# A change to a kernel

A Trainium2 kernel in raw Bass. Each change is traced through the code before it is run; then its result is given, and at the end why.

## The inputs

The reference program's inputs, by name, type and shape:

~~~text
L0_attn_x: float32 [16, 512, 256]
L0_attn_ln1_g: float32 [256]
L0_attn_ln1_b: float32 [256]
L0_attn_ln2_g: float32 [256]
L0_attn_ln2_b: float32 [256]
L0_attn_W_qkv: float32 [256, 768]
L0_attn_W_O: float32 [256, 256]
L0_attn_b_O: float32 [256]
L0_attn_W_ug: float32 [256, 384]
L0_attn_b_ug: float32 [384]
L0_attn_B_w: float32 [256, 128]
L0_attn_A: float32 [128]
L0_attn_C_w: float32 [128, 256]
L0_attn_mlp_W1: float32 [256, 1024]
L0_attn_mlp_b1: float32 [1024]
L0_attn_mlp_W2: float32 [1024, 256]
L0_attn_mlp_b2: float32 [256]
L0_ffn_gate_w: float32 [256, 8]
L0_ffn_dense_1_w: float32 [8, 1024, 256]
L0_ffn_dense_1_b: float32 [8, 1024]
L0_ffn_dense_2_w: float32 [8, 256, 512]
L0_ffn_dense_2_b: float32 [8, 256]
L0_c: float32 [16, 256]
L0_wmod: float32 [256, 1536]
~~~

## The kernel

This version passes the check below. Parts that the changes do not touch are left out, as marked.

~~~python
import math
from contextlib import ExitStack
import concourse.bass as bass
from concourse import mybir
ALU = mybir.AluOpType
ACT = mybir.ActivationFunctionType
AX = mybir.AxisListType
F32 = mybir.dt.float32
F16 = mybir.dt.float16
BF16 = mybir.dt.bfloat16
I32 = mybir.dt.int32
U32 = mybir.dt.uint32
P = 128
D = 256
KD = D // P
L = 512
TT = L // P
WIN = 64
NW = L // WIN
H = 16
DH = D // H
PAIRS = H // 2
# ... lines 23 to 38 left out
        self.sem, self.per = sem, per
    def at(self, i, n):
        return max(i * self.per + n, 0) if isinstance(i, int) else i * self.per + n
# ... lines 42 to 48 left out
    def counter(self, name, per=1):
        return Counter(self.ctx.enter_context(self.nc.semaphore(self.phase + name)), per)
# ... lines 51 to 84 left out
    pe.matmul(out, lhs[0], rhs[1], start=False, stop=False)
    return pe.matmul(out, lhs[1], rhs[0], start=False, stop=stop)
class Startup:
    def __init__(self, nc, ctx, din, w, scratch, out, n_rows, banks):
        self.din, self.w, self.scratch, self.out, self.n_rows, self.pm = din, w, scratch, out, n_rows, banks
        self.NB = din["cT"].shape[2]
        self.jobs = [
            (w["qk"], din["Wqk"], None), (w["v"], din["Wv"], None), (w["drive"], din["Bw"], din["Wu"]),
            (w["g"], din["Wg"], None), (w["o"], din["WO"], None), (w["c"], din["Cw"], None),
            (w["w1"], din["W1"], None), (w["w2"], din["W2"], None), (w["gate"], din["gate_w"], None),
        ]
        self.rows = [(w["bg3"], din["b_g"]), (w["bo3"], din["b_O"]), (w["b23"], din["mlp_b2"])]
        m = Memory(nc, ctx, "setup_")
        self.stage = [m.sb(f"stage{j}", [P, dst[0].shape[1], dst[0].shape[2]]) for j, (dst, _, _) in enumerate(self.jobs)]
        self.added = m.sb("added", [P, KD, S])
        self.wmod = m.sb("wmod", [P, KD, 6 * D])
        self.cT = m.sb("cT", [P, KD, self.NB])
        self.th = m.sb("th", [P, KD, self.NB])
        self.sc = m.sb("sc", [P, KD, self.NB])
        self.mod = m.sb("mod", [self.NB, 6 * D])
        self.sgn = m.sb("sgn", [self.NB, D])
        self.neg = m.sb("neg", [self.NB, D])
        self.maskg = m.sb("maskg", [P, 2, 4])
        self.blank = m.sb("blank", [P, BLANK, 2])
        self.zeros = m.sb("zeros", [P, ROWS // P, 2 * D])
        self.brow = m.sb("brow", [1, 3, D])
        self.parts = m.sb("parts", [1, 3, 3, D], BF16)
        self.c_in = m.counter("c_in")
        self.b_in = m.counter("b_in")
        self.v_in = m.counter("v_in")
        self.c_made = m.counter("c_made")
        self.mod_mm = m.counter("mod_mm")
        self.mod_sb = m.counter("mod_sb")
        self.mod_out = m.counter("mod_out")
# ... lines 119 to 125 stand in the diff
        self.bparts = m.counter("bparts")
        self.bsplit = m.counter("bsplit")
        self.blanked = m.counter("blanked")
        self.blank_out = m.counter("blank_out")
        self.job_in = [m.counter(f"job_in{j}") for j in range(5)]
        self.group = [0, 1, 2, 3, 3, 3, 4, 4, 4]
        self.mod_in = [m.counter(f"mod_in{n}") for n in range(3)]
    def arrived(self, eng, j):
        eng.wait_ge(self.job_in[self.group[j]].sem, (16, 16, 32, 48, 48)[self.group[j]])
    def load_modulation(self, act):
        act.dma_start(self.cT[:], self.din["cT"]).then_inc(self.c_in.sem, 16)
        src = self.din["wmod"].rearrange("(k p) n -> p k n", p=P)
        for n in range(3):
            act.dma_start(self.wmod[:, :, n * 512:(n + 1) * 512], src[:, :, n * 512:(n + 1) * 512]
                          ).then_inc(self.mod_in[n].sem, 16)
    def load_job(self, sp, j):
        _, src, plus = self.jobs[j]
        sp.dma_start(self.stage[j][:], src.rearrange("(k p) n -> p k n", p=P)).then_inc(self.job_in[self.group[j]].sem, 16)
        if plus is not None:
            sp.dma_start(self.added[:], plus.rearrange("(k p) n -> p k n", p=P)).then_inc(self.job_in[self.group[j]].sem, 16)
    def load_vectors(self, sp):
        w, din = self.w, self.din
        for dst, src in ((w["g1"], din["ln1_g"]), (w["b1"], din["ln1_b"]), (w["bu"], din["b_u"]), (w["A"], din["A"]),
                         (w["g2"], din["ln2_g"]), (w["b2"], din["ln2_b"]), (w["mb1"], din["mlp_b1"])):
            sp.dma_start(dst[:], src).then_inc(self.v_in.sem, 16)
        for j, (_, b) in enumerate(self.rows):
            sp.dma_start(self.brow[:, j, :], b.rearrange("(a n) -> a n", a=1)).then_inc(self.b_in.sem, 16)
    def store_shift_and_scale(self, sp):
        sp.wait_ge(self.mod_sb.sem, 2)
        sp.dma_start(self.scratch["mod"][:, 0:2 * D], self.mod[:, 0:2 * D]).then_inc(self.mod_out.sem, 16)
    def store_rest(self, sp):
        sp.wait_ge(self.mod_sb.sem, 13)
        sp.dma_start(self.scratch["mod"][:, 2 * D:], self.mod[:, 2 * D:]).then_inc(self.mod_out.sem, 16)
# ... lines 159 to 163 left out
    def copy_constants(self, sp):
        sp.wait_ge(self.bparts.sem, 1)
        for name in ("twoI", "maskq", "pick"):
            sp.dma_start(self.w[name][WIN:P], self.w[name][0:WIN]).then_inc(self.b_in.sem, 16)
# ... lines 168 to 178 left out
    def high_part(self, act, j):
# ... lines 180 to 184 left out
        act.copy(dst[0][:], self.stage[j][:]).then_inc(self.high.sem, 1)
# ... lines 186 to 189 left out
    def modulation(self, pe):
        pe.wait_ge(self.c_made.sem, 3)
        for n in range(3):
            pe.wait_ge(self.mod_in[n].sem, 16)
            for k in range(KD):
                last = pe.matmul(self.pm[n][0:self.NB, :], self.sc[:, k, :], self.wmod[:, k, n * 512:(n + 1) * 512],
                                 start=(k == 0), stop=(k == KD - 1))
            last.then_inc(self.mod_mm.sem, 1)
    def silu(self, dve):
        dve.wait_ge(self.c_made.sem, 1)
        dve.scalar_tensor_tensor(out=self.sc[:], in0=self.th[:], scalar=1.0, in1=self.cT[:], op0=ALU.add,
                                 op1=ALU.mult).then_inc(self.c_made.sem, 1)
        dve.wait_ge(self.c_made.sem, 2)
        dve.tensor_scalar(self.sc[:], self.sc[:], 0.5, None, ALU.mult).then_inc(self.c_made.sem, 1)
    def copy_modulation(self, dve, n):
        dve.wait_ge(self.mod_mm.sem, n + 1)
        dve.tensor_copy(self.mod[:, n * 512:(n + 1) * 512], self.pm[n][0:self.NB, :]).then_inc(self.mod_sb.sem, 1)
    def raise_scale(self, dve, half, done):
        scale_ = self.mod[:, (3 * half + 1) * D:(3 * half + 2) * D]
        dve.wait_ge(self.mod_sb.sem, done)
        dve.tensor_scalar(scale_, scale_, 1.0, None, ALU.add).then_inc(self.mod_sb.sem, 1)
    def floor_gate(self, dve, half, done):
        gate_ = self.mod[:, (3 * half + 2) * D:(3 * half + 3) * D]
        dve.wait_ge(self.mod_sb.sem, done)
        dve.tensor_scalar(self.sgn[:], gate_, 0.0, 2.0, ALU.is_ge, ALU.mult).then_inc(self.mod_sb.sem, 1)
        dve.tensor_scalar(self.neg[:], gate_, -1.0, None, ALU.mult).then_inc(self.mod_sb.sem, 1)
        dve.wait_ge(self.mod_sb.sem, done + 2)
        dve.scalar_tensor_tensor(out=gate_, in0=self.neg[:], scalar=0.25, in1=gate_, op0=ALU.max,
                                 op1=ALU.max).then_inc(self.mod_sb.sem, 1)
        dve.wait_ge(self.mod_sb.sem, done + 3)
        dve.scalar_tensor_tensor(out=gate_, in0=self.sgn[:], scalar=-1.0, in1=gate_, op0=ALU.add,
                                 op1=ALU.mult).then_inc(self.mod_sb.sem, 1)
    def first_modulation(self, dve):
        self.copy_modulation(dve, 0)
        self.raise_scale(dve, 0, 1)
    def other_modulation(self, dve):
        self.floor_gate(dve, 0, 4)
        self.raise_scale(dve, 1, 8)
        self.floor_gate(dve, 1, 9)
    def add_drive(self, dve):
        src = self.stage[2]
# ... lines 231 to 237 stand in the diff
        for part in range(2):
            dve.tensor_scalar(self.w["nc"][part][:], self.w["c"][part][:], -1.0, None, ALU.mult
                              ).then_inc(self.shaped.sem, 1)
    def split_rows(self, pool):
        pool.wait_ge(self.b_in.sem, 48)
        for q in range(3):
            pool.tensor_copy(self.parts[:, :, q, :], self.brow[:]).then_inc(self.bparts.sem, 1)
            pool.wait_ge(self.bparts.sem, 2 * q + 1)
            if q < 2:
                pool.tensor_tensor(self.brow[:], self.brow[:], self.parts[:, :, q, :], ALU.subtract
                                   ).then_inc(self.bparts.sem, 1)
                pool.wait_ge(self.bparts.sem, 2 * q + 2)
    def constants(self, pool):
        n = 0
        def step(ins):
            nonlocal n
            n += 1
            ins.then_inc(self.filled.sem, 1)
            pool.wait_ge(self.filled.sem, n)
        step(pool.memset(self.w["identf"][:], 1.0))
        step(pool.affine_select(out=self.w["identf"][:], in_=self.w["identf"][:], compare_op=ALU.is_equal, fill=0.0,
                                base=0, pattern=[[-1, P]], channel_multiplier=1))
        for name in ("identb", "identh"):
            step(pool.tensor_copy(self.w[name][:], self.w["identf"][:]))
        pool.sem_inc(self.made.sem, 1)
        step(pool.memset(self.maskg[:], 1.0))
        for par in range(2):
            v = self.maskg[:, par, :]
            step(pool.affine_select(out=v, in_=v, compare_op=ALU.is_ge, fill=0.0, base=-DH * par,
# ... lines 267 to 273 stand in the diff
            step(pool.memset(self.w[name][:], 0.0))
        step(pool.tensor_copy(self.w["twoI"][0:WIN, 0:WIN], self.w["identf"][0:WIN, 0:WIN]))
        step(pool.tensor_copy(self.w["twoI"][0:WIN, WIN:P], self.w["identf"][0:WIN, 0:WIN]))
        for var in range(2):
            v = self.w["maskq"][0:WIN, var, :, :]
            step(pool.affine_select(out=v, in_=v, compare_op=ALU.is_gt, fill=MASKED, base=0,
                                    pattern=[[0, 4], [1, P]], channel_multiplier=-1))
            step(pool.affine_select(out=v, in_=v, compare_op=ALU.is_ge, fill=MASKED, base=WIN,
                                    pattern=[[0, 4], [-1, P]], channel_multiplier=1))
            if var == 1:
                step(pool.affine_select(out=v, in_=v, compare_op=ALU.is_ge, fill=MASKED, base=-WIN,
                                        pattern=[[0, 4], [1, P]], channel_multiplier=0))
        step(pool.memset(self.w["pick"][:], -1.0))
        step(pool.affine_select(out=self.w["pick"][:], in_=self.w["pick"][:], compare_op=ALU.is_equal, fill=0.0,
                                base=0, pattern=[[-1, 4], [0, P]], channel_multiplier=1))
        step(pool.memset(self.w["before"][:], 1.0))
        step(pool.affine_select(out=self.w["before"][:], in_=self.w["before"][:], compare_op=ALU.is_gt, fill=0.0,
                                base=0, pattern=[[1, P]], channel_multiplier=-1))
        step(pool.memset(self.w["ones"][:], 1.0))
        for name in ("xTh", "xTl"):
            step(pool.memset(self.w[name][:, :, 0:WIN], 0.0))
        step(pool.memset(self.w["Kz"][:].bitcast(F32), 0.0))
        step(pool.memset(self.w["mx"][:], 0.0))
        step(pool.memset(self.w["halfone"][:], 0.0))
        for a in range(2):
            step(pool.memset(self.w["halfone"][:, a, DH * a:DH * a + DH], 1.0))
        step(pool.memset(self.w["V"][:], 0.0))
        pool.sem_inc(self.made.sem, 1)
    def blanks(self, pool):
        pool.memset(self.zeros[:], 0.0).then_inc(self.blanked.sem, 1)
        pool.memset(self.blank[:], 0.0).then_inc(self.blanked.sem, 1)
        pool.wait_ge(self.blanked.sem, 2)
        pool.iota(self.blank[:, :, 0:1].bitcast(I32), pattern=[[0, BLANK // ROWS], [1, ROWS]], base=self.n_rows,
                  channel_multiplier=0).then_inc(self.blanked.sem, 1)
def mixer(nc, din, w, keep, scratch, out, NB):
    with ExitStack() as ctx:
        m = Memory(nc, ctx, "mixer_")
        x = m.sb("x", [P, TT, D])
        shsc = m.sb("shsc", [P, 2, D])
        nrm, x1 = keep["nrm"], keep["x1"]
        h = m.sb("h", [P, TT, D])
        hres = m.sb("hres", [P, TT, D])
        stats = m.sb("stats", [P, 2 * TT, 6])
        mv = m.sb("mv", [P, 2 * TT, 2])
        ve = m.sb("ve", [P, 2 * TT])
        rs = m.sb("rs", [P, 2 * TT])
        nt = m.sb("nt", [P, 2 * TT])
        off = m.sb("off", [P, TT])
        xTf = m.sb("xTf", [P, KD, L])
        Qh = m.sb("Qh", [P, 2, NW, 2, WIN], F16)
        Ql = m.sb("Ql", [P, 2, NW, 2, WIN], F16)
        xTh, xTl, V, mx = (w[n] for n in ("xTh", "xTl", "V", "mx"))
        Kt = m.sb("Kt", [P, 2, 2, L], F16)
        Kz = w["Kz"]
        drv = m.sb("drv", [P, L])
        st = m.sb("st", [P, L])
        sth = m.sb("sth", [P, L], F16)
        stl = m.sb("stl", [P, L], F16)
        prob = m.sb("prob", [P, 2, PAIRS * P])
        rden = m.sb("rden", [P, 2, KD, WIN])
        on = m.sb("on", [P, 2, KD, WIN])
        oTh = m.sb("oTh", [P, 2, L], F16)
        oTl = m.sb("oTl", [P, 2, L], F16)
        mix = m.sb("mix", [P, TT, D])
        sc = m.ps("sc", [P, 4, 512])
        pj = m.ps("pj", [P, 2, 512])
        pv = m.ps("pv", [P, 512])
        pm = m.ps("pm", [P, 512])
        maxT = pm[:, 0:P // 2].bitcast(BF16)
# ... lines 343 to 350 stand in the diff
        s_moments = m.counter("s_moments", 16)
        x1_moments = m.counter("x1_moments", 8)
        n1_sb = m.counter("n1_sb", TT)
        n1_out, x1_out, n1_in = keep["n1_out"], keep["x1_out"], keep["n1_in"]
        s_seed = m.counter("s_seed", 2 * SEED)
        s_rstd = m.counter("s_rstd", 2 * NEWTON + SHIFT)
        s_norm0 = m.counter("s_norm0", 4)
        s_h = m.counter("s_h", 2)
        s_norm1 = m.counter("s_norm1", 4)
        h_kept = m.counter("h_kept", 16)
        xT_mm = m.counter("xT_mm", 2)
        xT_f = m.counter("xT_f", 2)
        xT_hi = m.counter("xT_hi", 2)
        xT_lo = m.counter("xT_lo", 2)
        q_mm = m.counter("q_mm", 2)
        q_hi = m.counter("q_hi", 4)
        q_lo = m.counter("q_lo", 4)
        k_mm = m.counter("k_mm", 2)
# ... lines 369 to 376 stand in the diff
        st_hi = m.counter("st_hi", 1)
        st_lo = m.counter("st_lo", 1)
        q_scores = m.counter("q_scores", 2 * NW)
        maxed = m.counter("maxed", NW)
        maxT_mm = m.counter("maxT_mm", NW)
        maxT_sb = m.counter("maxT_sb", NW)
        k_scores = m.counter("k_scores", NW)
        exped = m.counter("exped", NW)
        pv_mm = m.counter("pv_mm", NW)
        recip = m.counter("recip", NW)
        o_norm = m.counter("o_norm", NW)
        oT_hi = m.counter("oT_hi", NW)
        oT_lo = m.counter("oT_lo", NW)
        gate_mm = m.counter("gate_mm", 2)
        out_mm = m.counter("out_mm", TT)
        gate_sb = m.counter("gate_sb", 2)
        gated = m.counter("gated", TT)
        mixed = m.counter("mixed", TT)
        x1_sb = m.counter("x1_sb", TT)
        gate_out = m.counter("gate_out", 16 * TT)
        h_first = m.counter("h_first")
        start = Startup(nc, ctx, din, w, scratch, out, NB * L, [pm[:], pv[:], sc[:, 3, :]])
        block = ctx.enter_context(nc.Block(no_gpsimd_drain=True))
        pvT = [bank[:, 0:2 * KD * WIN].rearrange("p (v g q) -> p v g q", v=2, g=KD) for bank in (pv, pj[:, 1, :])]
        steps = range(NW + 3)
        NORMS = {2: (5, 6), 3: (7,), NW: (8,)}
        def by_window(ap):
            return ap.rearrange("p (n q) -> p n q", n=NW)
        def loop(eng, body):
            body(0, False)
            with eng.Fori(1, NB - 1) as b:
                body(b, False)
            body(NB - 1, True)
        @block.sync
        def _(sp):
            def load(b):
                load_x(b)
                load_modulation(b)
            def load_tile(b, t):
                sp.dma_start(x[:, t, :], din["x"][bass.ds(b, 1), t * P:(t + 1) * P, :].rearrange(
                    "a p d -> (a p) d")).then_inc(x_in.sem, 16)
            def load_x(b):
                for t in range(TT):
                    load_tile(b, t)
# ... lines 421 to 426 stand in the diff
            def body(b, more):
                sp.wait_ge(k_lo.sem, k_lo.at(b, 2))
                for j in range(4):
                    r = slice(32 * j, 32 * j + 32)
                    sp.dma_start(Kz[r, j % 2, :, :, WIN:], Kt[r, :, :, :]).then_inc(k_spread.sem, 16)
                if isinstance(b, int) and b == 0:
                    start.store_bias_rows(sp)
# ... lines 434 to 439 stand in the diff
                    start.store_blanks(sp)
                gate = scratch["mod"][bass.ds(b, 1), 5 * D:6 * D].to_broadcast([P, D])
                for n, (part, t) in enumerate((("gate", 0), ("gate", 1), ("x", 0), ("gate", 2), ("x", 1), ("gate", 3),
                                               ("x", 2), ("x", 3))):
                    if more and n == 0:
# ... lines 445 to 450 stand in the diff
                    elif more:
                        load_tile(b + 2, t)
                    if n > 5 and not (isinstance(b, int) and b == 0):
                        sp.wait_ge(n1_sb.sem, n1_sb.at(b - 1, 2 * n - 10))
                        store_n1(b - 1, 2 * n - 12)
                if more:
                    load_modulation(b + 2)
                sp.wait_ge(x1_sb.sem, x1_sb.at(b, TT))
                sp.dma_start(scratch["x1"][bass.ds(b, 1), :, :].rearrange("a (t p) d -> p (a t) d", p=P),
                             x1[:]).then_inc(x1_out.sem, 16)
            load_x(0)
            start.load_job(sp, 0)
            start.load_vectors(sp)
            for j in range(1, len(start.jobs)):
                start.load_job(sp, j)
            start.store_shift_and_scale(sp)
            sp.wait_ge(start.mod_out.sem, 16)
            load_modulation(0)
            sp.wait_ge(s_norm0.sem, 4)
            sp.wait_ge(s_h.sem, 2)
            load(1)
            start.copy_constants(sp)
            body(0, True)
            with sp.Fori(1, NB - 2) as b:
                body(b, True)
            body(NB - 2, False)
            sp.wait_ge(xT_mm.sem, 2 * NB)
            sp.wait_ge(n1_out.sem, n1_out.at(NB - 2, 0))
            sp.dma_start(nrm[:], scratch["n1"][0, :, :].rearrange("(t p) d -> p t d", p=P)).then_inc(n1_in.sem, 16)
            body(NB - 1, False)
            sp.wait_ge(start.blank_out.sem, 48)
            sp.wait_ge(start.v_in.sem, 16 * 7)
            sp.wait_ge(gate_out.sem, 16 * TT * NB)
        @block.tensor
        def _(pe):
            def transpose_x(b):
                pe.wait_ge(s_norm1.sem, s_norm1.at(b, 4))
                pe.wait_ge(maxed.sem, maxed.at(b, 0))
                for k in range(KD):
                    for t in range(TT):
                        last = pe.transpose(x_bank[k][:, t * P:(t + 1) * P], nrm[:, t, k * P:(k + 1) * P],
                                            w["identf"][:])
                    last.then_inc(xT_mm.sem, 1)
            def columns(out, weight, c, done):
                for k in range(KD):
                    last = hi_lo_products(pe, out, [a[:, k, c:c + P] for a in weight],
                                          [a[:, k, WIN:] for a in (xTh, xTl)], k == 0, k == KD - 1)
# ... lines 498 to 504 stand in the diff
                                              [a[:, k, :] for a in w["v"]], k == 0, k == KD - 1)
                last.then_inc(v_mm.sem, 1)
            def made_once(b, *made):
                if isinstance(b, int) and b == 0:
                    for sig, count in made:
                        pe.wait_ge(sig.sem, count)
            def project_keys(b):
                made_once(b, (start.made, 2), (start.low, 3))
                pe.wait_ge(xT_lo.sem, xT_lo.at(b, 2))
                for c in range(2):
                    columns(k_bank[c], w["qk"], (2 + c) * P, k_mm)
            def project(b):
                pe.wait_ge(gate_sb.sem, gate_sb.at(b, 0))
                for c in range(2):
                    columns(q_bank[c], w["qk"], c * P, q_mm)
                pe.wait_ge(mixed.sem, mixed.at(b, -1))
# ... lines 521 to 529 stand in the diff
                return a[half_rows(h), c, n, :, :].rearrange("p a q -> p (a q)")
            def scores_by_query(b, n):
                var = 1 if n == 0 else 0
                if n == 0:
                    pe.wait_ge(q_lo.sem, q_lo.at(b, 4))
                else:
                    pe.wait_ge(maxed.sem, maxed.at(b, n))
                for h in range(2):
                    r = half_rows(h)
                    pe.matmul(sc[:, h, :], w["twoI"][r, :], w["maskq"][r, var, :, :], start=True, stop=False)
                for c in range(2):
                    for j in range(2):
                        for h in range(2):
                            at = (2 * c + j) * P
                            last = pe.matmul(sc[:, h, at:at + P], queries(Qh, h, c, n),
                                             Kz[half_rows(h), j, 0, c, WIN * n:WIN * n + P], start=False,
                                             stop=(c + j == 2))
                            if c + j == 2:
                                last.then_inc(q_scores.sem, 1)
            def scores_by_key(b, n):
                pe.wait_ge(maxT_sb.sem, maxT_sb.at(b, n + 1))
                if n > 0:
                    pe.wait_ge(exped.sem, exped.at(b, n))
                var = 1 if n == 0 else 0
                for h in range(2):
                    r = half_rows(h)
                    pe.matmul(sc[:, 2 + h, :], w["maskq"][r, var, 0, :],
                              w["twoI"][r, :].unsqueeze(1).to_broadcast([WIN, 4, P]), start=True, stop=False)
                for c in range(2):
                    for j in range(2):
                        at = (2 * c + j) * P
                        keys = slice(WIN * n, WIN * n + P)
                        for h in range(2):
                            r = half_rows(h)
                            pe.matmul(sc[:, 2 + h, at:at + P], w["pick"][r, 2 * c + j, :], w["shift"][r, n % 2, :],
                                      start=False, stop=False)
                        for i, q in ((0, Qh), (0, Ql), (1, Qh)):
                            for h in range(2):
                                last = pe.matmul(sc[:, 2 + h, at:at + P], Kz[half_rows(h), j, i, c, keys],
                                                 queries(q, h, c, n), start=False, stop=(c + j == 2 and i == 1))
# ... lines 570 to 575 stand in the diff
                    pe.wait_ge(o_norm.sem, o_norm.at(b, n - 1))
                for g in range(KD):
                    for a in range(2):
                        for j in range(4):
                            at = (j // 2 * 4 + g * 2 + j % 2) * P + WIN * a
                            r = slice(2 * DH * j, 2 * DH * j + 2 * DH)
                            pe.matmul(pvT[n % 2][r, 0, g, :], V[:, n, 4 * g + j, a, :], prob[:, n % 2, at:at + WIN],
                                      start=(a == 0), stop=(a == 1))
                heads = prob[:, n % 2, :].rearrange("p (h g j a q) -> p h j a g q", h=2, g=KD, j=2, a=2)
                for a in range(2):
                    for j in range(4):
                        r = slice(2 * DH * j, 2 * DH * j + 2 * DH)
                        last = pe.matmul(pvT[n % 2][r, 1, :, :], w["halfone"][:, a, :], heads[:, j // 2, j % 2, a, :, :],
# ... lines 589 to 595 stand in the diff
                        hi_lo_products(pe, out, [a[:, k, tok:tok + P] for a in (xTh, xTl)],
                                       [a[:, k, :] for a in w["g"]], k == 0, False)
                    last = pe.matmul(out, w["ones"][:], w["bg3"][:], start=False, stop=True)
                last.then_inc(gate_mm.sem, 1)
            def outputs(b, t):
                pe.wait_ge(oT_lo.sem, oT_lo.at(b, 2 * t + 2))
                if t == 0:
                    pe.wait_ge(st_lo.sem, st_lo.at(b, 1))
                    pe.wait_ge(maxT_sb.sem, maxT_sb.at(b, NW))
                elif t == 1:
                    pe.wait_ge(exped.sem, exped.at(b, NW))
                elif t == 3:
                    pe.wait_ge(o_norm.sem, o_norm.at(b, NW))
                tok = slice(t * P, (t + 1) * P)
                att, y = out_bank[t][:, 0:D], out_bank[t][:, D:]
                hi_lo_products(pe, y, [sth[:, tok], stl[:, tok]], [a[:, 0, :] for a in w["c"]], True, True)
                for par in range(2):
                    hi_lo_products(pe, att, [a[:, par, tok] for a in (oTh, oTl)],
                                   [a[:, par, :] for a in w["o"]], par == 0, False)
                hi_lo_products(pe, att, [sth[:, tok], stl[:, tok]], [a[:, 0, :] for a in w["nc"]], False, False)
                pe.matmul(att, w["ones"][:], w["bo3"][:], start=False, stop=True).then_inc(out_mm.sem, 1)
            def body(b, last):
                project(b)
                for s in steps:
                    if s == 0:
                        made_once(b, (start.b_in, 96))
                        pe.wait_ge(k_spread.sem, k_spread.at(b, 64))
                    if s < NW:
# ... lines 624 to 634 stand in the diff
                        gates(b, 1)
                    if 0 <= s - 2 < NW:
                        values(b, s - 2)
                    if s == NW:
                        made_once(b, (start.shaped, 3))
                        outputs(b, 0)
                    if s == NW and not last:
                        transpose_x(b + 1)
                    if s < NW:
                        pe.wait_ge(maxed.sem, maxed.at(b, s + 1))
                        pe.transpose(maxT, mx[:, s % 2, :], w["identb"][:]).then_inc(maxT_mm.sem, 1)
                    if s == 0:
                        made_once(b, (start.low, 6), (start.bsplit, 16 * 9))
                        gates(b, 0)
                    if s == NW + 1:
                        outputs(b, 1)
                    if s == NW + 2:
                        outputs(b, 2)
                outputs(b, 3)
                if not last:
                    project_keys(b + 1)
            start.modulation(pe)
            pe.wait_ge(start.made.sem, 1)
            transpose_x(0)
            project_keys(0)
            loop(pe, body)
        @block.scalar
        def _(act):
            def affine(b):
                for k in range(KD):
                    act.wait_ge(xT_mm.sem, xT_mm.at(b, k + 1))
                    if k == 0:
                        act.wait_ge(xT_lo.sem, xT_lo.at(b, 0))
                    act.activation(xTf[:, k, :], x_bank[k], ACT.Identity, bias=w["b1"][:, k:k + 1],
                                   scale=w["g1"][:, k:k + 1]).then_inc(xT_f.sem, 1)
                for k in range(KD):
                    act.wait_ge(xT_f.sem, xT_f.at(b, k + 1))
                    act.copy(xTh[:, k, WIN:], xTf[:, k, :]).then_inc(xT_hi.sem, 1)
            def normalize_x1(b, tiles):
                done = (NB, NEWTON) if isinstance(b, int) and b == NB - 2 else (b + 2, 2 * NEWTON)
                act.wait_ge(s_rstd.sem, s_rstd.at(done[0], done[1] + SHIFT))
                act.wait_ge(x1_out.sem, x1_out.at(b + 1, 0))
                for t in tiles:
                    act.activation(x1[:, t, :], x1[:, t, :], ACT.Identity, bias=off[:, t:t + 1],
                                   scale=rs[:, TT + t:TT + t + 1]).then_inc(n1_sb.sem, 1)
            def high_keys(b):
                for c in range(2):
                    act.wait_ge(k_mm.sem, k_mm.at(b, c + 1))
                    act.copy(Kt[:, 0, c, :], k_bank[c]).then_inc(k_hi.sem, 1)
            def open_gates(b, u):
                act.wait_ge(gate_mm.sem, gate_mm.at(b, u + 1))
                if u == 0:
                    act.wait_ge(x1_sb.sem, x1_sb.at(b, 0))
                act.activation(mix[:, 2 * u:2 * u + 2, :].rearrange("p t d -> p (t d)"), gate_bank[u],
                               ACT.Tanh, scale=0.5).then_inc(gate_sb.sem, 1)
            def body(b, last):
                for c in range(2):
                    act.wait_ge(q_mm.sem, q_mm.at(b, c + 1))
                    for par in range(2):
                        act.mul(Qh[:, c, :, par, :], by_window(q_bank[c]), w["parity"][:, par:par + 1]
                                ).then_inc(q_hi.sem, 1)
                act.wait_ge(drive_mm.sem, drive_mm.at(b, 1))
# ... lines 697 to 706 stand in the diff
                        n = s - 1
                        act.wait_ge(k_scores.sem, k_scores.at(b, n + 1))
                        act.activation(prob[:, n % 2, :].rearrange("p (c j) -> p c j", c=2), sc[:, 2:4, :],
                                       ACT.Exp, scale=SCALE).then_inc(exped.sem, 1)
                    if s == 1:
                        act.wait_ge(scanned.sem, scanned.at(b, 1))
                        act.copy(sth[:], st[:]).then_inc(st_hi.sem, 1)
                    if s < 2:
                        open_gates(b, s)
                    if 0 <= s - 3 < NW:
                        n = s - 3
                        act.wait_ge(o_norm.sem, o_norm.at(b, n + 1))
                        act.copy(oTh[:, :, WIN * n:WIN * n + WIN], on[:, n % 2, :, :]).then_inc(oT_hi.sem, 1)
                    if s in (6, 7) and not (isinstance(b, int) and b == 0):
                        normalize_x1(b - 1, (2 * s - 12, 2 * s - 11))
                    if s == NW + 1 and not last:
                        affine(b + 1)
                if not last:
                    high_keys(b + 1)
            start.load_modulation(act)
            start.tanh(act)
            for j in range(6):
                start.high_part(act, j)
            act.wait_ge(start.v_in.sem, 16 * 7)
            affine(0)
            for j in range(6, 9):
                start.high_part(act, j)
            act.wait_ge(start.shaped.sem, 1)
            high_keys(0)
            loop(act, body)
        def moments(dve, b, src, tiles):
            for t in tiles:
                dve.bn_stats(stats[:, t, :], src[:, t, :]).then_inc(s_moments.sem, 1)
# ... lines 740 to 784 left out
        def _(dve):
            def split_x(b):
                for k in range(KD):
                    dve.wait_ge(xT_hi.sem, xT_hi.at(b, k + 1))
                    dve.tensor_tensor(xTl[:, k, WIN:], xTf[:, k, :], xTh[:, k, WIN:], ALU.subtract
# ... lines 790 to 805 left out
            def body(b, last):
# ... lines 807 to 810 left out
                for c in range(2):
                    dve.wait_ge(q_hi.sem, q_hi.at(b, 2 * c + 2))
                    for par in range(2):
                        dve.scalar_tensor_tensor(out=Ql[:, c, :, par, :], in0=by_window(q_bank[c]),
                                                 scalar=w["parity"][:, par:par + 1], in1=Qh[:, c, :, par, :],
                                                 op0=ALU.mult, op1=ALU.subtract).then_inc(q_lo.sem, 1)
                if not last:
                    layer_norms(dve, b + 1, 2)
                for s in steps:
# ... lines 820 to 823 left out
                    if s < NW:
                        dve.wait_ge(q_scores.sem, q_scores.at(b, 2 * s + 2))
                        dve.tensor_reduce(mx[:, s % 2, :].rearrange("p (h r) -> p h r", h=2)[:, :, 0:4],
                                          sc[:, 0:2, :].rearrange("p h (j k) -> p h j k", j=4),
# ... lines 828 to 830 left out
                    if 0 <= s - 3 < NW:
# ... lines 832 to 847 left out
                    elif s == 3:
                        aggregate(dve, NB, 1)
                    if s < NW:
# ... lines 851 to 857 left out
                    if s == NW + 2 and not last:
                        split_x(b + 1)
                    if s > NW:
                        mix_tokens(b, s - NW - 1)
# ... lines 862 to 865 left out
            def refine(half):
# ... lines 867 to 875 left out
                dve.sem_inc(s_rstd.sem, NEWTON + (SHIFT if half else 0) - 10)
# ... lines 877 to 911 left out
        def _(pool):
            def inverse_deviation(b, half):
# ... lines 914 to 922 left out
                elif half == 1:
                    pool.sem_inc(s_rstd.sem, SHIFT)
# ... lines 925 to 932 left out
            def body(b, last):
# ... lines 934 to 942 left out
                for n in range(NW):
                    tok = slice(WIN * n, WIN * n + WIN)
# ... lines 945 to 957 left out
            pool.sem_inc(s_h.sem, 2)
# ... lines 959 to 963 left out
def mlp(nc, din, w, x_w, scratch, out, NB, keep, capacity):
    assert NB <= 2 * E
    with ExitStack() as ctx:
# ... lines 967 to 999 left out
        pj = m.ps("pj", [P, 2, 512])
# ... lines 1001 to 1080 left out
        def _(pe):
            def transpose_x(b):
                for k in range(KD):
# ... lines 1084 to 1086 left out
                    for t in range(TT):
                        last = pe.transpose(pj[:, k, t * P:(t + 1) * P], nrm[:, t, k * P:(k + 1) * P],
                                            w["identf"][:])
                    last.then_inc(xT_mm.sem, 1)
            def hidden(b, c):
# ... lines 1092 to 1095 left out
                for k in range(KD):
                    last = hi_lo_products(pe, pj[:, c % 2, :], [a[:, k, c * P:(c + 1) * P] for a in w["w1"]],
# ... lines 1098 to 1159 left out
        def _(act):
            def copy_rows(a):
                for u in range(2):
                    act.wait_ge(hT_mm.sem, hT_mm.at(a, u + 1))
                    act.copy(hT[:, 2 * u:2 * u + 2, :, :].rearrange("p t i q -> p (t i q)"), pt[:, u, :]
                             ).then_inc(hT_sb.sem, 1)
            def x_parts(b):
                for k in range(KD):
                    act.wait_ge(xT_mm.sem, xT_mm.at(b, k + 1))
                    act.activation(xTf[:, k, :], pj[:, k, :], ACT.Identity, bias=w["b2"][:, k:k + 1],
                                   scale=w["g2"][:, k:k + 1]).then_inc(xT_f.sem, 1)
                for k in range(KD):
                    act.wait_ge(xT_f.sem, xT_f.at(b, k + 1))
                    act.copy(xT[0][:, k, :], xTf[:, k, :]).then_inc(xT_hi.sem, 1)
# ... lines 1174 to 1183 left out
            def body(b, behind, last):
                if behind >= 3:
                    weigh(b - 3)
                for c in range(FMC + 1):
# ... lines 1188 to 1191 left out
                    if c < FMC:
                        act.wait_ge(hid_mm.sem, hid_mm.at(b, c + 1))
                        low_done(act, b, c - HB)
                        act.activation(hid[:, c % HB, :], pj[:, c % 2, :], ACT.Gelu, bias=w["mb1"][:, c:c + 1]
                                       ).then_inc(hid_f.sem, 1)
                    if c > 0:
                        act.wait_ge(hid_f.sem, hid_f.at(b, c))
                        act.copy(hd[0][:, c - 1, :], hid[:, (c - 1) % HB, :]).then_inc(hid_hi.sem, 1)
# ... lines 1200 to 1204 left out
                for _, area, places in piece(b):
                    act.copy(places[0], area).then_inc(piece_hi.sem, 1)
# ... lines 1207 to 1395 left out
def plan(nc, keep, capacity, n_tiles):
    with ExitStack() as ctx:
# ... lines 1398 to 1401 left out
        tile, ex, before, first = (row(n, n_tiles) for n in ("tile", "ex", "before", "first"))
# ... lines 1403 to 1405 left out
        made = m.counter("made")
# ... lines 1407 to 1409 left out
        def _(pool):
            pool.iota(start[:], pattern=[[capacity, E]], base=0, channel_multiplier=0,
                      allow_small_or_imprecise_dtypes=True).then_inc(made.sem, 1)
            pool.iota(tile[:], pattern=[[1, n_tiles]], base=0, channel_multiplier=0,
                      allow_small_or_imprecise_dtypes=True).then_inc(made.sem, 1)
            pool.memset(ones[:], 1.0).then_inc(made.sem, 1)
        @block.vector
        def _(dve):
# ... lines 1418 to 1420 left out
            dve.wait_ge(made.sem, 3)
# ... lines 1422 to 1453 left out
def expert_weights(nc, din, x, first):
    with ExitStack() as inner:
# ... lines 1456 to 1473 left out
        def _(act):
            for n, (_, area, places) in enumerate(jobs):
                act.wait_ge(loaded.sem, 16 * (n + 1))
                act.copy(places[0], area).then_inc(split_hi.sem, 1)
# ... lines 1478 to 1484 left out
def experts(nc, w, x, keep, scratch, out, capacity, n_tiles):
# ... lines 1486 to 1491 left out
    with ExitStack() as ctx:
# ... lines 1493 to 1504 left out
        pv = m.ps("pv", [P, 2, 512])
        py = m.ps("py", [P, 2, 512])
# ... lines 1507 to 1511 left out
        g_sb, v_sb, v_cut = m.counter("g_sb", 4), m.counter("v_sb", 4), m.counter("v_cut", 2)
# ... lines 1513 to 1551 left out
        def _(pe):
# ... lines 1553 to 1561 left out
            def up(tile, u, e):
                pe.wait_ge(xT_sb.sem, xT_sb.at(tile, 1))
                for q in range(2):
                    pe.wait_ge(g_sb.sem, g_sb.at(tile - 1, 2 * q + 2))
                    pe.wait_ge(v_sb.sem, v_sb.at(tile - 1, 2 * q + 2))
                    for part, bank in ((0, pg), (1, pv)):
# ... lines 1568 to 1600 left out
        def _(act):
            def copy_rows(tile, u):
                act.wait_ge(turned.sem, turned.at(tile, 1))
                act.copy(xT[:, u, :, :, :].rearrange("p i k r -> p (i k) r"), pt[:]).then_inc(xT_sb.sem, 1)
            def body(tile, i, s):
                u = s % 2
                e = expert_of(act, tile)
                def gates_and_values(q):
                    act.wait_ge(h_f.sem, h_f.at(tile - 1, q + 1))
                    act.wait_ge(up_mm.sem, up_mm.at(tile, q + 1))
                    for dst, bank, bias, fn, done in ((g, pg, 0, ACT.Gelu_apprx_sigmoid, g_sb),
                                                      (v, pv, FC, ACT.Identity, v_sb)):
# ... lines 1613 to 1615 left out
                def high(q):
                    act.wait_ge(down_mm.sem, down_mm.at(tile - 1, 0))
                    act.wait_ge(h_f.sem, h_f.at(tile, q + 1))
                    act.copy(flat(h[0], u, q), hf[:, q, :]).then_inc(h_hi.sem, 1)
# ... lines 1620 to 1629 left out
        def _(dve):
            def body(tile, i, s):
                u = s % 2
                def cut(q):
                    dve.wait_ge(v_sb.sem, v_sb.at(tile, 2 * q + 2))
# ... lines 1635 to 1703 left out
def program(nc, din, out, scratch, NB):
    capacity = NB * L + ROWS
    with ExitStack() as ctx:
# ... lines 1707 to 1716 left out
        with ExitStack() as dense:
# ... lines 1718 to 1729 left out
            with ExitStack() as mixer_only:
# ... lines 1731 to 1746 left out
                for name in ("xTh", "xTl"):
                    const(name, [P, KD, WIN + L], F16)
                const("Kz", [P, 2, 2, 2, WIN + L], F16)
                const("V", [P, NW, PAIRS, 2, 2 * DH])
# ... lines 1751 to 1804 left out
~~~

## The check

Each version is built for the chip and then run in the instruction-level simulator with its race detector on. The run must end, and the outputs must be finite and agree with the reference within bounds. A version can fail by a data race, a semaphore race, a deadlock, NaN or inf, wrong values, a read of memory that it has not written, or a refusal by the build. The simulator fills memory that was never written with NaN and refuses most reads of bytes that still belong to an earlier tile.

## Change 1, to the kernel above

~~~diff
--- before.py
+++ after.py
@@ -119,7 +119,6 @@
         self.summed = m.counter("summed")
         self.high = m.counter("high")
         self.low = m.counter("low")
-        self.grouped = m.counter("grouped")
         self.shaped = m.counter("shaped")
         self.filled = m.counter("filled")
         self.made = m.counter("made")
@@ -231,7 +230,7 @@
         self.arrived(dve, 2)
         dve.tensor_tensor(src[:], src[:], self.added[:], ALU.add).then_inc(self.summed.sem, 1)
     def parity(self, dve):
-        dve.wait_ge(self.grouped.sem, 1)
+        dve.wait_ge(self.made.sem, 2)
         dve.tensor_reduce(self.w["parity"][:], self.maskg[:], AX.X, ALU.add).then_inc(self.shaped.sem, 1)
     def negate(self, dve):
         dve.wait_ge(self.low.sem, 6)
@@ -267,7 +266,6 @@
                                     pattern=[[-2 * DH, 4]], channel_multiplier=1))
             step(pool.affine_select(out=v, in_=v, compare_op=ALU.is_ge, fill=0.0, base=DH * par + DH - 1,
                                     pattern=[[2 * DH, 4]], channel_multiplier=-1))
-        pool.sem_inc(self.grouped.sem, 1)
         for name in ("bg3", "bo3", "b23"):
             step(pool.memset(self.w[name][:], 0.0))
         for name in ("twoI", "maskq", "shift"):
@@ -343,8 +341,8 @@
         x_bank = k_bank = [sc[:, 0, :], sc[:, 1, :]]
         q_bank = [pj[:, 0, :], pj[:, 1, :]]
         drive_bank = sc[:, 2, :]
-        v_bank = [sc[:, 3, :], pj[:, 0, :], pj[:, 1, :], pv[:]]
-        gate_bank = [pj[:, 0, :], pj[:, 1, :]]
+        v_bank = [sc[:, 3, :], pj[:, 0, :]]
+        gate_bank = [pj[:, 1, :], pj[:, 0, :]]
         out_bank = [pm[:], sc[:, 2, :], sc[:, 3, :], pv[:]]
         x_in = m.counter("x_in", 16 * TT + 16)
         dve_passed, pool_passed = m.counter("dve_passed"), m.counter("pool_passed")
@@ -369,8 +367,9 @@
         k_hi = m.counter("k_hi", 2)
         k_lo = m.counter("k_lo", 2)
         k_spread = m.counter("k_spread", 64)
-        v_mm = m.counter("v_mm", 4)
+        v_mm = m.counter("v_mm", 2)
         v_sb = m.counter("v_sb", 4)
+        v_moved = m.counter("v_moved", 16 * (NW - 1))
         drive_mm = m.counter("drive_mm", 1)
         drive_sb = m.counter("drive_sb", 1)
         scanned = m.counter("scanned", 1)
@@ -421,6 +420,10 @@
             def store_n1(b, t):
                 sp.dma_start(scratch["n1"][bass.ds(b, 1), t * P:(t + 2) * P, :].rearrange("a (t p) d -> p (a t) d", p=P),
                              x1[:, t:t + 2, :]).then_inc(n1_out.sem, 16)
+            def move_values(n):
+                if n > 0:
+                    sp.dma_start(V[0:WIN, n], V[WIN:P, n - 1]).then_inc(v_moved.sem, 16)
+                sp.dma_start(V[WIN:P, n], V[0:WIN, n + 1]).then_inc(v_moved.sem, 16)
             def load_modulation(b):
                 row = scratch["mod"][bass.ds(b, 1), 0:2 * D].rearrange("a (i d) -> a i d", i=2)
                 sp.dma_start(shsc[:], row.to_broadcast([P, 2, D])).then_inc(x_in.sem, 16)
@@ -434,6 +437,9 @@
                 sp.wait_ge(x1_sb.sem, x1_sb.at(b, 0))
                 sp.wait_ge(s_h.sem, s_h.at(b, 2))
                 sp.dma_start(hres[:], h[:]).then_inc(h_kept.sem, 16)
+                sp.wait_ge(v_sb.sem, v_sb.at(b, 4))
+                for n in (0, 2):
+                    move_values(n)
                 if isinstance(b, int) and b == 0:
                     start.store_rest(sp)
                     sp.wait_ge(start.mod_out.sem, 32)
@@ -445,6 +451,10 @@
                         sp.wait_ge(s_h.sem, s_h.at(b, 4))
                     else:
                         sp.wait_ge(maxed.sem, maxed.at(b, n + 1))
+                    if n == 1:
+                        sp.wait_ge(v_moved.sem, v_moved.at(b, 16 * 3))
+                    if n in (1, 2):
+                        move_values(2 * n + 2)
                     if part == "gate":
                         sp.dma_start(scratch["xs"][bass.ds(b * L + t * P, P), D:2 * D], gate
                                      ).then_inc(gate_out.sem, 16)
@@ -498,7 +508,7 @@
                 last.then_inc(done.sem, 1)
             def value_rows(u):
                 for i in range(2):
-                    t0 = WIN * (2 * u + i)
+                    t0 = WIN + P * (2 * u + i)
                     for k in range(KD):
                         last = hi_lo_products(pe, v_bank[u][:, i * D:(i + 1) * D],
                                               [a[:, k, t0:t0 + P] for a in (xTh, xTl)],
@@ -521,9 +531,8 @@
                 columns(drive_bank, w["drive"], 0, drive_mm)
                 made_once(b, (start.mod_sb, 4))
                 value_rows(0)
-                for u in (1, 2):
-                    pe.wait_ge(q_lo.sem, q_lo.at(b, 2 * u))
-                    value_rows(u)
+                pe.wait_ge(q_lo.sem, q_lo.at(b, 2))
+                value_rows(1)
             def half_rows(h):
                 return slice(WIN * h, WIN * h + WIN)
             def queries(a, h, c, n):
@@ -570,6 +579,10 @@
                 last.then_inc(k_scores.sem, 1)
             def values(b, n):
                 pe.wait_ge(exped.sem, exped.at(b, n + 1))
+                if n == 0:
+                    pe.wait_ge(v_moved.sem, v_moved.at(b, 16 * 3))
+                elif n == 4:
+                    pe.wait_ge(v_moved.sem, v_moved.at(b, 16 * 7))
                 if n == 1:
                     pe.wait_ge(gate_sb.sem, gate_sb.at(b, 2))
                 elif n > 1:
@@ -589,7 +602,8 @@
                                          start=(a == 0), stop=(a == 1))
                 last.then_inc(pv_mm.sem, 1)
             def gates(b, u):
-                pe.wait_ge(v_sb.sem, v_sb.at(b, 2 * u + 2))
+                if u == 1:
+                    pe.wait_ge(v_sb.sem, v_sb.at(b, 4))
                 for i in range(2):
                     out, tok = gate_bank[u][:, i * D:(i + 1) * D], WIN + (2 * u + i) * P
                     for k in range(KD):
@@ -624,11 +638,10 @@
                         scores_by_query(b, s)
                     if s == 0:
                         pe.wait_ge(mixed.sem, mixed.at(b, 0))
-                        value_rows(3)
                     if s == 1:
                         pe.wait_ge(drive_sb.sem, drive_sb.at(b, 1))
                     if s == 1:
-                        pe.wait_ge(v_sb.sem, v_sb.at(b, 1))
+                        pe.wait_ge(v_sb.sem, v_sb.at(b, 2))
                     if 0 <= s - 1 < NW:
                         scores_by_key(b, s - 1)
                     if s == 1:
@@ -697,10 +710,9 @@
                 act.wait_ge(scanned.sem, scanned.at(b, 0))
                 act.activation(drv[:], drive_bank, ACT.Identity, bias=w["bu"][:, 0:1]).then_inc(drive_sb.sem, 1)
                 for u in range(4):
-                    act.wait_ge(v_mm.sem, v_mm.at(b, u + 1))
-                    blocks = V[:, 2 * u:2 * u + 2].rearrange("p n i a (c d) -> p (n i) (a c) d", c=2)
-                    act.copy(blocks[:, :, 0:4:3, :],
-                             v_bank[u].rearrange("p (m a d) -> p m a d", m=2 * PAIRS, a=2)
+                    act.wait_ge(v_mm.sem, v_mm.at(b, u // 2 + 1))
+                    act.copy(V[:, 2 * u + 1].rearrange("p i a (c d) -> p i (a c) d", c=2)[:, :, 0:4:3, :],
+                             v_bank[u // 2][:, u % 2 * D:(u % 2 + 1) * D].rearrange("p (m a d) -> p m a d", m=PAIRS, a=2)
                              ).then_inc(v_sb.sem, 1)
                 for s in steps:
                     if 0 <= s - 1 < NW:
~~~

### Trace

1. The hunks in order.
 - `grouped` counter deleted.
 - `parity` waits `made` ≥ 2 instead of `grouped` ≥ 1.
 - Pool's `sem_inc(self.grouped.sem, 1)` deleted.
 - `v_bank` shrinks to `sc[:, 3]`, `pj[:, 0]`; `gate_bank` becomes `pj[:, 1]`, `pj[:, 0]`.
 - `v_mm` counts 2 per trip; new `v_moved` counts 16*7 = 112.
 - SP gains `move_values(n)`, SBUF-to-SBUF copies of halves of `V`.
 - SP waits `v_sb` 4, then moves n = 0, 2.
 - SP waits `v_moved` 48 at loop n = 1, then moves 4 (n = 1) and 6 (n = 2).
 - `value_rows` starts at `WIN + P * (2 * u + i)`.
 - `project` issues rows 0 and 1, the second after `q_lo` 2.
 - `values` waits `v_moved` 48 at n = 0 and 112 at n = 4.
 - `gates` waits `v_sb` 4 only for u = 1.
 - `value_rows(3)` goes; the wait at s = 1 becomes `v_sb` 2.
 - ACT copies only to `V[:, 2 * u + 1]`.

2. `parity`. `maskg` is finished by `step` calls, each waiting on `filled`, before the final `pool.sem_inc(self.made.sem, 1)`. Both `made` increments are inside `constants`, which waits only on `filled`, its own counter. The removed signal sat between them, so DVE starts this reduce later but needs nothing new from another engine. No name `grouped` remains in the printed code.

3. Do the new rows hold the right tokens? Window n needs padded columns 64n to 64n+127. For u = 0, i = 0, t0 = 64: window 1. For u = 0, i = 1, t0 = 192: window 3. For u = 1, t0 = 320 and 448: windows 5 and 7. The last read ends at 576 = WIN + L, in bounds. ACT trip u reads `v_bank[u // 2]`, columns `u % 2 * D` onward, into `V[:, 2u+1]`: windows 1, 3, 5, 7 match.

4. Shapes of the ACT copy. `V[:, 2u+1]` is [128, 8, 2, 32]; the rearrangement gives [128, 8, 4, 16] and `0:4:3` picks two of four. The source is 256 columns as [128, 8, 2, 16]. The shapes agree, and `(a c)` merges since the step of a is 32 and of c is 16. ScalarE may read PSUM and write SBUF.

5. Even windows. `V[0:WIN, n] <- V[WIN:P, n - 1]` takes columns 64n to 64n+63, the first half of window n. `V[WIN:P, n] <- V[0:WIN, n + 1]` takes 64(n+1) onward, the second half. For n = 0 the first half is padding. Who writes it? `pool.memset(self.w["V"][:], 0.0)`, never overwritten there, so it stays zero. The off-diagonal blocks of odd windows are zeros from the same memset, so every DMA byte is written. PE's `made` 2 wait in `project_keys(0)` precedes `v_mm`, which ACT awaits, which SP awaits.

6. DMA counts. n = 0 gives one copy, n = 2 two: 48. n = 4 and 6 give four: 64 more, 112 in all. Could later copies fill the count of 48? The Trainium skill's DMA page warns that two DMAs in flight on one semaphore can satisfy an intermediate wait. Here SP waits 48 before issuing move 4, so 48 means exactly the first three landed; 112 needs all seven. Trip b+1 starts only after `v_sb` 4(b+1)+4, which follows PE past its 112 wait. Each threshold therefore has a single set of increments that meets it.

7. Reads of `V` on PE. `values(b, 0)` waits 48, covering windows 0 and 2; SP issued those copies after `v_sb` 4, so odd windows are covered too. Windows 4 and 6 come after 112. Overwriting: ACT in b+1 waits `v_mm` of b+1, completed after PE's `values(b, 7)` and after PE's 112 wait, so neither PE nor a DMA still reads. SP's next copies follow `v_sb` of b+1. Closed both ways.

8. Bank `pj[:, 0]`. Query columns c = 0, then `value_rows(1)`. `q_lo` 2 means DVE finished both parities of c = 0, itself after `q_hi` 2 from ACT. Next `gates(b, 1)` waits `v_sb` 4, after ACT trips u = 2 and 3. The next trip's queries wait `gate_sb` of both gates.

9. Bank `pj[:, 1]`. Query c = 1, then `gates(b, 0)` with no wait of its own. `scores_by_query(b, 0)` earlier in the same PE stream waits `q_lo` 4, so both readers are finished. `values(b, 1)` then waits `gate_sb` 2. The last odd window is read before `outputs(b, 3)` passes `o_norm` NW, so the next query write is safe.

10. Bank `sc[:, 3]`. `value_rows(0)` follows `mixed.at(b, -1)`, which covers output tile 2 there. `scores_by_key(b, 0)` waits `v_sb` 2: trips u = 0 and 1 are the readers. With the old value 1 there would be a collision; 2 closes it. `pv` keeps `mixed.at(b, 0)` before `values`.

11. Each pair of groups in a value bank uses disjoint columns and runs one after the other; a `first_mm` clears bits, not data, by the Trainium skill's PSUM page, so the finished columns survive.

12. Cycle through SP? `values(b, 0)` now needs SP past `x1_sb.at(b, 0)` and `s_h.at(b, 2)`. ACT's `open_gates(b, 0)` already waits `x1_sb.at(b, 0)` before the first exp, which `values(b, 0)` already needed. SP's startup already waits `s_h` 2 before `body(0)`. `v_sb` 4 needs `q_lo` 2, `drive_mm` and the previous scan, none dependent on SP's later lines as printed.

13. `values(b, 4)` at s = 6 needs SP through n = 2: `maxed` 2 and 3, made from scores at s = 1 and 2, and `s_h.at(b, 4)`. Is that h finished by then? ACT's `normalize_x1` at s = 6 waits on `s_rstd` of the next batch with both halves done. The names suggest the second half follows h, and `NORMS` puts a late stage at s = 3; the producer lines are left out.

14. In trip 0, SP also passes `store_rest` (`mod_sb` 13) and `store_blanks` before n = 1. DVE's `other_modulation` and Pool's `blanks` have no printed wait on PE's window loop, but their places in the queues are left out. This is a remaining possibility of a hang, without a printed line that makes one.

15. Weighing. Contents, counts, banks and orders close on printed lines. The riskiest new access is PE's read of even windows, closed by PE's waits for `v_moved.at(b, 16 * 3)` and `v_moved.at(b, 16 * 7)` with SP's own 48 wait. The residual risk is a cycle in trip 0 through SP's startup stores. The forecast is that the version passes.

Verdict before the run: it passes the check (chance of passing: 84 in 100).

### Result

The version passed the check.

## Why change 1 passed

A near version failed with a semaphore race:

~~~text
SemaphoreRace: PE (I-1392) waits for semaphore $128 mixer_v_moved >= 160, which can be met by SP (I-165) (incremented it to 128), SP (I-166) (incremented it to 144), SP (I-167) (incremented it to 160) and also by SP (I-167) (incremented it to 160), SP (I-191) (incremented it to 176), SP (I-192) (incremented it to 192): on hardware the wait may pass after either.
~~~

From that version to this one:

~~~diff
--- before.py
+++ after.py
@@ -452,4 +452,6 @@
                     else:
                         sp.wait_ge(maxed.sem, maxed.at(b, n + 1))
+                    if n == 1:
+                        sp.wait_ge(v_moved.sem, v_moved.at(b, 16 * 3))
                     if n in (1, 2):
                         move_values(2 * n + 2)
~~~

The risky point is one counter, `v_moved`, that counts seven copies per trip and is waited on part way. `values(b, 0)` waits for `v_moved.at(b, 16 * 3)`, meant as "the three copies of `move_values(0)` and `move_values(2)` have landed".

In this version SP waits for the same 48 at n == 1, before it issues `move_values(4)`. So no fourth copy is in flight below that count, and 48 can only come from the first three. The 112 of `values(b, 4)` needs all seven. The next trip's copies follow its `v_sb` wait, which PE can feed only after passing 112.

The near version lacks only that SP wait. Its message names a PE wait for 160, which is 112 + 48, so the second trip's `values`. The first set is I-165, I-166 and I-167 (128, 144, 160); I-191 and I-192 follow to 176 and 192 and are likely the two copies of `move_values(4)`. Two of those plus one of the first three would also make 160, before windows 0 and 2 are complete.

The rule is in the message and in the Trainium skill's DMA page: DMAs in flight on one semaphore can fill an intermediate count, and same-queue DMAs need not complete in order. The pass is the simulator's; a chip was not run.

The trace in hindsight. The forecast was right. Step 6 decided it: it asked whether later copies could fill the 48 and closed that with SP's own wait before move 4, exactly the line the near version lacks. Step 7 supplied the other half, reuse of `V` across trips. Step 13 rested on left-out lines and on names ("The names suggest the second half follows h"), and step 14 left a hang in trip 0 open. The pass settles both for the simulated run.

To carry over. When several DMAs share one semaphore and a consumer waits for a partial count, check that the next DMA on it is ordered after that wait or after the DMAs that the wait counts, for example by the issuing engine's own wait for that same count.
